# A change to a kernel

A Trainium2 kernel in raw Bass. Each change is traced through the code before it is run; then its result is given, and at the end why.

## The inputs

The reference program's inputs, by name, type and shape:

~~~text
x: float32 [3125, 256]
src: int32 [50000]
dst: int32 [50000]
edge_weight1: float32 [50000, 1]
L0_gnn_mW1: float32 [513, 256]
L0_gnn_mb1: float32 [256]
L0_gnn_ln_g: float32 [256]
L0_gnn_ln_b: float32 [256]
L0_gnn_mW2: float32 [256, 256]
L0_gnn_mb2: float32 [256]
L0_gnn_uW1: float32 [512, 256]
L0_gnn_ub1: float32 [256]
L0_gnn_uW2: float32 [256, 256]
L0_gnn_ub2: float32 [256]
L0_mix_Wqkv: float32 [1536, 256]
L0_mix_Wout: float32 [256, 512]
L0_mix_bout: float32 [256]
L0_ffn_gamma: float32 [256]
L0_ffn_beta: float32 [256]
L0_ffn_Wr: float32 [256, 8]
L0_ffn_br: float32 [8]
L0_ffn_W1: float32 [8, 256, 512]
L0_ffn_b1: float32 [8, 512]
L0_ffn_W2: float32 [8, 512, 256]
L0_ffn_b2: float32 [8, 256]
~~~

## The kernel

This version passes the check below. Parts that the changes do not touch are left out, as marked.

~~~python
import concourse.bass as bass
from concourse import mybir
from contextlib import ExitStack
# ... lines 4 to 9 stand in the diff
ALU = mybir.AluOpType
ACT = mybir.ActivationFunctionType
AX = mybir.AxisListType
# ... lines 13 to 15 left out
class Steps:
    def __init__(self, engine, semaphore):
        self.engine, self.semaphore, self.count, self.turns = engine, semaphore, 0, None
    def did(self, instruction):
        instruction.then_inc(self.semaphore, 1)
        self.count += 1
    def join(self):
        self.engine.wait_ge(self.semaphore, self.count if self.turns is None else self.turns + self.count)
# ... lines 24 to 28 left out
def gps_layer(nc, x, src, dst, edge_weight1, mW1, mb1, ln_g, ln_b, mW2, mb2, uW1, ub1, uW2, ub2,
              Wqkv, Wout, bout, gamma, beta, Wr, br, W1, b1, W2, b2, out):
    N, D = x.shape
    E = src.shape[0]
    NP = 125
    NB = N // NP
    EC = E // NP
    KD = D // 128
    G = 2
    UE = 128 * G
# ... lines 39 to 44 stand in the diff
    PLACES = RUNS * CHUNK
    UNIT_CHUNKS = UE // CHUNK
    UNITS = ((E + NB * GROUPS * (CHUNK - 1)) // CHUNK + NB * (UNIT_CHUNKS - 1)) // UNIT_CHUNKS
    TILES = UNITS * G
    CHUNKS = UNITS * UNIT_CHUNKS
    LOADS = 4
    LT = TILES // LOADS
# ... lines 52 to 55 left out
    NE, _, HID = W1.shape
    HC = HID // 128
    TOPK = 2
# ... lines 59 to 68 stand in the diff
    with ctx:
        def sem(name):
            return ctx.enter_context(nc.semaphore(name))
        base = (nc.sbuf_base + 31) // 32 * 32
        place, size_of, filled, cursor = {}, {}, {}, [base]
        def region(name, size):
            place[name], size_of[name], filled[name] = cursor[0], size, 0
            cursor[0] += (size + 31) // 32 * 32
# ... lines 77 to 83 stand in the diff
        def inside(name, shape, dt, owner):
            t = at(name, shape, dt, owner, filled[owner])
            filled[owner] += nbytes(shape, dt)
            assert filled[owner] <= size_of[owner], (owner, name, filled[owner])
            return t
        NODE = NB * D * 4
# ... lines 90 to 100 left out
        res = at("res_t", [128, NB, D], F32, "res")
        xn = at("xn_t", [128, NB, D], F32, "blocks")
        agg = at("agg_t", [128, NB, D], F32, "blocks")
        xnT = at("xnT_t", [128, NB, KD, 128], F32, "turned")
# ... lines 105 to 110 stand in the diff
            t = at(name, shape, dt, owner, early[0])
            early[0] += nbytes(shape, dt)
            return t
        src_i, dst_i = (first_use(n, [128, EC], I32) for n in ("src_i_t", "dst_i_t"))
        d2_f, src_f, row_f, place_f = (first_use(n, [128, EC], F32) for n in ("d2_f_t", "src_f_t", "row_f_t", "place_f_t"))
# ... lines 116 to 151 stand in the diff
        wout_nat = at("wout_nat_t", [128, KD, NQ], F32, "work", 28672)
        dst_stage = [at(f"dst_stage{i}", [128, D], F32, "work", 1024 * i) for i in range(2)]
        kv_sq = at("kv_sq_t", [128, 2 * NQ], F32, "work", 2048)
# ... lines 155 to 184 left out
        BATCH = 5
# ... lines 186 to 206 left out
        iota = s("iota", [128, 256])
        earlier = s("earlier", [128, 128])
# ... lines 209 to 230 left out
        wmean = at("wmean", [128, KD * 2 * HEADS], F32, "work", 15360)
        lb_bc = at("lb_bc_t", [128, KD, 128], F32, "work", 17408)
        shift = at("shift_t", [128, D], F32, "work", 18432)
# ... lines 234 to 239 stand in the diff
        fence = s("fence", [1, TURN])
        nw_t = s("nw_t", [128, 2, G])
# ... lines 242 to 281 left out
        ps = ctx.enter_context(nc.psum_tensor("ps", [128, 8, 512], F32))
        def bank(b, n=512, rows=128, first=0):
            return ps[0:rows, b, first:first + n]
        edges_in, x_in, mw1_in, bw_in = sem("edges_in"), sem("x_in"), sem("mw1_in"), sem("bw_in")
        wmix_in, small_in, upd_w_in, uw1_in = sem("wmix_in"), sem("small_in"), sem("upd_w_in"), sem("uw1_in")
        zeros_out, recs_in = sem("zeros_out"), sem("recs_in")
        consts, fills, sort_consts = sem("consts"), sem("fills"), sem("sort_consts")
        dve_step, act_step, pool_step = sem("dve_step"), sem("act_step"), sem("pool_step")
# ... lines 290 to 301 stand in the diff
        kv_ps, sq_sb, v_sb, ss_ok, kvsd_ok, kn_ok, dots_ps = (sem(n) for n in (
            "kv_ps", "sq_sb", "v_sb", "ss_ok", "kvsd_ok", "kn_ok", "dots_ps"))
        wrg_ok, router_ps, logit0_ok, hpre_ps, mixed_ps, mixed_ok, hpre_sb = (sem(n) for n in (
            "wrg_ok", "router_ps", "logit0_ok", "hpre_ps", "mixed_ps", "mixed_ok", "hpre_sb"))
        wkv_centered, diag_ok, mixP_ps, mixP_sb, mixG_ps, mixG_sb = (sem(n) for n in (
            "wkv_centered", "diag_ok", "mixP_ps", "mixP_sb", "mixG_ps", "mixG_sb"))
        row_in = [sem(f"row_in{k}") for k in range(TURN)]
        hot_ready, hotT_ps, hotT_sb, pre_ps, pre_sb, msg1_sb, msg1n_sb = (sem(n) for n in (
            "hot_ready", "hotT_ps", "hotT_sb", "pre_ps", "pre_sb", "msg1_sb", "msg1n_sb"))
        hot_weight, rstd_ok, newton_step = sem("hot_weight"), sem("rstd_ok"), sem("newton_step")
        msg1T_ps, msg1T_sb, msg1T_lo_sb, w2_split, msg2_ps, msg2_sb, sum_ps, sum_sb = (sem(n) for n in (
            "msg1T_ps", "msg1T_sb", "msg1T_lo_sb", "w2_split", "msg2_ps", "msg2_sb", "sum_ps", "sum_sb"))
        aggT_ps, aggT_sb, hid_ps, hid_pre, hid_sb, upd_ps, x2_ok = (sem(n) for n in (
            "aggT_ps", "aggT_sb", "hid_ps", "hid_pre", "hid_sb", "upd_ps", "x2_ok"))
        var2_ok, sd2_ok, rstd2_ok, xm_ok, x2T_ps, x2T_sb, logit_ps = (sem(n) for n in (
            "var2_ok", "sd2_ok", "rstd2_ok", "xm_ok", "x2T_ps", "x2T_sb", "logit_ps"))
        gap_ok, exp_ok, hotk_ok, route_ps, tile_ok = (sem(n) for n in (
            "gap_ok", "exp_ok", "hotk_ok", "route_ps", "tile_ok"))
        token_ok, xm_out, total_in, list_ok, list_read, list_ps, rows_ok = (sem(n) for n in (
            "token_ok", "xm_out", "total_in", "list_ok", "list_read", "list_ps", "rows_ok"))
        w1_in, w2_in = sem("w1_in"), sem("w2_in")
        slot_in = [sem(f"slot_in{k}") for k in range(4)]
        added = [sem(f"added{i}") for i in range(2)]
        total_zero, gate_ok, sz_sb = sem("total_zero"), sem("gate_ok"), sem("sz_sb")
        sum_in, sum_ok = [sem(f"sum_in{g}") for g in range(5)], sem("sum_ok")
        sxT_ps, sxT_sb, sh_ps, sh_pre, sh_sb, shT_ps, shT_lead, shT_sb, sy_ps, sy_sb = (sem(n) for n in (
# ... lines 328 to 334 stand in the diff
        LAST = UNITS + 9
        PEEL = (UNITS // TURN - 1) * TURN
# ... lines 337 to 346 left out
        def after(engine, semaphore, count):
            if not isinstance(count, int) or count > 0:
                engine.wait_ge(semaphore, count)
# ... lines 350 to 379 left out
        def _(sp):
            sp.dma_start(src_i[0:NP, :], src.rearrange("(p c) -> p c", p=NP)).then_inc(src_in, 16)
            sp.dma_start(dst_i[0:NP, :], dst.rearrange("(p c) -> p c", p=NP)).then_inc(edges_in, 16)
            sp.dma_start(d2_f[0:NP, :], edge_weight1.rearrange("(p c) a -> p (c a)", p=NP)).then_inc(edges_in, 16)
# ... lines 384 to 390 stand in the diff
            sp.dma_start(bw[0:1, :], mb1.rearrange("(a n) -> a n", a=1)).then_inc(bw_in, 16)
            sp.dma_start(bw[1:2, :], mW1[2 * D:2 * D + 1, :]).then_inc(bw_in, 16)
            sp.dma_start(w2c_raw[:], mW2.rearrange("(k p) n -> p k n", p=128)).then_inc(small_in, 16)
            with nc.allow_non_contiguous_dma("vectors of 256 values, one value a partition"):
                for t, v in ((g_col, ln_g), (b_col, ln_b), (ub1_col, ub1), (gamma_col, gamma), (beta_col, beta)):
                    sp.dma_start(t[:], v.rearrange("(k p) -> p k", p=128)).then_inc(small_in, 16)
                sp.dma_start(mb2_bc[:], mb2.partition_broadcast(128)).then_inc(small_in, 16)
                sp.dma_start(wr_sb[:], Wr.rearrange("(k p) e -> p k e", p=128)).then_inc(small_in, 16)
                sp.dma_start(br_bc[:], br.partition_broadcast(128)).then_inc(small_in, 16)
            sp.dma_start(bias_bc[:], ub2.partition_broadcast(128)).then_inc(upd_w_in, 16)
            sp.dma_start(bout_bc[:], bout.partition_broadcast(128)).then_inc(upd_w_in, 16)
# ... lines 402 to 409 stand in the diff
                  .then_inc(recs_in, 16)
            sp.dma_start(flat(totals[1]).rearrange("p (a b) -> p a b", b=125),
                         zero_chunks[:, 0:125].unsqueeze(1).broadcast_to([128, N * D // 128 // 125, 125]))\
              .then_inc(total_zero, 16)
            for t in range(NB):
                sp.wait_ge(dst_sb, t + 1)
# ... lines 416 to 418 left out
            sp.wait_ge(mixG_sb, KD)
            sp.dma_start(uw1_sb[:], uW1.rearrange("(k p) n -> p k n", p=128)).then_inc(uw1_in, 16)
            sp.wait_ge(pre_ps, UNITS)
            for e in range(NE):
                sp.dma_start(w1_sb[:, e], W1[e].rearrange("(k p) h -> p k h", p=128)).then_inc(w1_in, 16)
# ... lines 424 to 431 left out
            for i in range(2):
                sp.wait_ge(added[i], 8 * SLOT_TILES)
            for g in range(5):
                F = slice(PART * g, PART * (g + 1))
                sp.dma_start(sum_a[:, F], flat(totals[0])[:, F]).then_inc(sum_in[g], 16)
            for g in range(5):
                F = slice(PART * g, PART * (g + 1))
                sp.wait_ge(sum_ok, g + 1)
                sp.dma_start(flat(out)[:, F], sum_a[:, F]).then_inc(stored, 16)
            sp.wait_ge(stored, 80)
        @block.gpsimd
        def _(pool):
            st = Steps(pool, pool_step)
            st.did(pool.iota(iota[:], [[1, 256]], channel_multiplier=0, allow_small_or_imprecise_dtypes=True))
            st.did(pool.memset(ident[:], 0.0))
# ... lines 447 to 452 stand in the diff
            pool.affine_select(out=earlier[:], in_=ones[:], compare_op=ALU.is_gt, fill=0.0, base=0,
                               pattern=[[1, 128]], channel_multiplier=-1).then_inc(consts, 1)
            st.did(pool.affine_select(out=bw_sel[:], in_=ones[0:2, :], compare_op=ALU.is_ge, fill=0.0, base=0,
                                      pattern=[[1, 128]], channel_multiplier=-NP))
            st.join()
            pool.affine_select(out=bw_sel[:], in_=bw_sel[:], compare_op=ALU.is_ge, fill=0.0, base=NP - 1,
                               pattern=[[-1, 128]], channel_multiplier=NP).then_inc(consts, 1)
            pool.memset(eps2_col[:], EPS * EPS).then_inc(consts, 1)
# ... lines 461 to 479 stand in the diff
                               pattern=[[0, GROUPS]], channel_multiplier=1).then_inc(sort_consts, 1)
            pool.iota(run_of[:], [[1, RUN_ROWS]], channel_multiplier=0,
# ... lines 482 to 490 stand in the diff
            for g in range(GROUPS):
                pool.wait_ge(sort_ok, g + 1)
                pool.wait_ge(chunk_ok, g + 1)
                for j in range(RUNS):
# ... lines 495 to 501 stand in the diff
            HALF = TURN // 2
            LATER = 3
# ... lines 504 to 538 left out
            pool.iota(token[:], [[0, TOPK], [1, NB]], base=1, channel_multiplier=NB,
                      allow_small_or_imprecise_dtypes=True).then_inc(token_ok, 1)
            pool.iota(spare_row[:], [[0, 1]], base=N + 1, channel_multiplier=1,
                      allow_small_or_imprecise_dtypes=True).then_inc(token_ok, 1)
# ... lines 543 to 564 left out
                fetch(n + AHEAD)
        @block.tensor
# ... lines 567 to 573 stand in the diff
                    m = turn(bank(4 - 2 * c + q // 4, 128, first=q % 4 * 128), wkv_nat[:, q, c * 128:c * 128 + 128], 128)
                m.then_inc(wT_ps, 1)
            for j in range(QC):
# ... lines 577 to 602 stand in the diff
                              group_d[0:NB + 1, :], start=True, stop=True).then_inc(prep_ps, 1)
                    pe.wait_ge(prep_ok, UNITS_LE_OK)
                    pe.matmul(bank(6, UNITS, rows=1), ones[0:NB, 0:1], unit_le[0:NB, :], start=True, stop=True)\
                      .then_inc(prep_ps, 1)
# ... lines 607 to 625 stand in the diff
            pe.wait_ge(wrg_ok, 1)
            for k in range(KD):
# ... lines 628 to 698 left out
                                  start=(j == 0), stop=(j == QC - 1))
                m.then_inc(mixG_ps, 1)
# ... lines 701 to 710 stand in the diff
            for c, blocks in enumerate(CH):
                t0, nb = blocks[0], len(blocks)
# ... lines 713 to 897 left out
        def stage_dst(act, t):
            act.wait_ge(tab_ps, t + 1)
            if t >= 2:
                act.wait_ge(dst_out[t % 2], 16 * (t // 2))
            act.activation(dst_stage[t % 2][0:NP, :], bank(4 + t % 2, D, rows=NP), ACT.Copy).then_inc(dst_sb, 1)
# ... lines 903 to 908 stand in the diff
            A(wkvT[:, 1, :], ps[:, 2:4, :].rearrange("p a n -> p (a n)"), ACT.Copy).then_inc(wT_sb, 1)
            act.wait_ge(wT_ps, 3)
            A(woutT[:].rearrange("p j n -> p (j n)"), ps[:, 0:2, :].rearrange("p a n -> p (a n)"), ACT.Copy)\
                .then_inc(wT_sb, 1)
            act.wait_ge(sort_consts, N_SORT)
            act.wait_ge(prep_ok, BOUNDS_OK)
# ... lines 915 to 931 stand in the diff
            for t in range(NB):
                act.wait_ge(xnT_ps, t + 1)
                A(xnT[:, t, :, 0:NP], bank(t % 2, KD * NP).rearrange("p (k n) -> p k n", k=KD), ACT.Copy)\
# ... lines 935 to 938 left out
            for t in range(NB):
# ... lines 940 to 943 left out
                A(kv_sq[0:NP, :], ps[0:NP, b:b + 2, :].rearrange("p a n -> p (a n)"), ACT.Square).then_inc(sq_sb, 1)
                if t >= 2:
                    act.wait_ge(dots_ps, t - 1)
                A(v_n[t % 2][0:NP, :], ps[0:NP, b + 1, :], ACT.Copy).then_inc(v_sb, 1)
                act.wait_ge(ss_ok, t + 1)
                A(kv_ss[0:NP, :], kv_ss[0:NP, :], ACT.Sqrt, bias=eps_col[0:NP, :], scale=1.0 / HD).then_inc(kvsd_ok, 1)
# ... lines 950 to 952 left out
            for c in range(KD):
                act.wait_ge(mixG_ps, c + 1)
                A(mixG[:, c, :], bank(2 + c, D), ACT.Copy, scale=1.0 / N).then_inc(mixG_sb, 1)
# ... lines 956 to 963 stand in the diff
                for f in range(KD):
                    m = A(xnT[:, blocks[0]:blocks[0] + len(blocks), f, 0:NP],
# ... lines 966 to 968 left out
            def edge_step(n, k):
                m_ = n - 6
                if here(m_, UNITS):
# ... lines 972 to 974 left out
                    A(msg1T_f[:, k % 2], bank(3 + k % 2, 128, first=SPLIT), ACT.Copy).then_inc(msg1T_sb, 1)
                m_ = n - 5
                kk = (k - 5) % TURN
                if here(m_, UNITS):
                    act.wait_ge(rstd_ok, m_ // 2 + 1 if isinstance(m_, int) else pairs + (k - 5) // 2 + 1)
                    after(act, msg1T_ps, m_ - 1)
                    for j in range(G):
                        m = A(msg1n[:, (k + 1) % 2, j, :], msg1[:, kk, j, :], ACT.Identity,
                              bias=nw_b[:, kk, j:j + 1], scale=nw_y[:, kk, j:j + 1])
# ... lines 984 to 999 left out
            pairs = 0
            for n in range(-1, TURN):
                edge_step(n, n % TURN)
            with act.Fori(1, UNITS // TURN - 1) as i:
                pairs = TURN // 2 * i
# ... lines 1005 to 1041 left out
            def slots_step(n, k):
                m_ = n - 3
                if here(m_, SLOT_TILES):
# ... lines 1045 to 1048 left out
                    A(slot_z[(k + 1) % 2][:], slot_y[(k + 1) % 2][:], ACT.Copy,
                      scale=gate_now[:, (k + 3) % 4:(k + 3) % 4 + 1]).then_inc(sz_sb, 1)
                m_ = n + 1
                if here(m_, SLOT_TILES):
                    act.wait_ge(sxT_ps, m_ + 1)
                    after(act, sh_ps, m_ - 1)
                    for c in range(KD):
                        m = A(slot_xT[(k + 1) % 2][:, c, :], bank(0, 128, first=c * 128), ACT.Identity,
                              bias=beta_col[:, c:c + 1], scale=gamma_col[:, c:c + 1])
# ... lines 1058 to 1081 left out
        def _(dve):
            st = Steps(dve, dve_step)
            def step(ins):
                st.did(ins)
# ... lines 1086 to 1091 stand in the diff
            step(dve.tensor_scalar(row_f[R], row_f[R], ROUND, None, ALU.add))
            step(dve.tensor_scalar(row_f[R], row_f[R], -ROUND, None, ALU.add))
# ... lines 1094 to 1104 stand in the diff
            step(dve.tensor_tensor_scan(cum_f[B], count_f[B], count_f[B], 0.0, ALU.add, ALU.bypass))
            by_group = lambda t: t[B].rearrange("p (g c) -> p g c", c=GC)
            step(dve.tensor_tensor(count_f[B], cum_f[B], count_f[B], ALU.subtract))
# ... lines 1108 to 1111 left out
            dve.tensor_copy(nw_t[B, 0, 0:1], group_k[B, 0:1]).then_inc(prep_ok, 1)
# ... lines 1113 to 1116 left out
            dve.tensor_copy(nw_t[B, 0, 0:1], unit_n[B]).then_inc(prep_ok, 1)
            step(dve.tensor_tensor_scan(first_k[B], group_k[B], group_k[B], 0.0, ALU.add, ALU.bypass))
            step(dve.tensor_tensor(first_k[B], first_k[B], group_k[B], ALU.subtract))
            step(dve.tensor_tensor(group_c[B], group_c[B], first_k[B], ALU.add))
# ... lines 1121 to 1128 stand in the diff
            dve.wait_ge(prep_ps, FIRST_PS)
            units = bank(6, 1, rows=NB + 1, first=EC)
            dve.scalar_tensor_tensor(group_d[C], units.broadcast_to([NB + 1, GROUPS]), float(UNIT_CHUNKS), group_c[C],
# ... lines 1132 to 1171 stand in the diff
            land(GROUPS - 1)
            dve.wait_ge(small_in, 16 * SMALL)
# ... lines 1174 to 1182 left out
            dve.memset(nw_t[:], 0.0).then_inc(wrg_ok, 1)
# ... lines 1184 to 1226 left out
            for t in range(NB):
# ... lines 1228 to 1239 left out
                dve.tensor_tensor(k_n[t % 2][R].rearrange("p (h d) -> p h d", d=HD),
                                  ps[R, b, :].rearrange("p (h d) -> p h d", d=HD),
                                  kv_rs[R].unsqueeze(2).broadcast_to([NP, HEADS, HD]), ALU.mult).then_inc(kn_ok, 1)
# ... lines 1243 to 1246 left out
            st.did(dve.tensor_copy(pair(k_n[0][0:HD, :])[:, :, 0:HD], pair(bank(6, rows=HD))[:, :, 0:HD]))
            st.did(dve.tensor_copy(pair(k_n[0][HD:128, :])[:, :, HD:128], pair(ps[HD:128, 6, :])[:, :, HD:128]))
            st.join()
            dve.memset(agg[:], 0.0).then_inc(diag_ok, 1)
            dve.wait_ge(diag_ok, 1)
            for t in range(NB):
                dve.wait_ge(mixed_ps, t + 1)
                dve.tensor_tensor(res[R, t, :], res[R, t, :], bank(t % 2, D, rows=NP), ALU.add).then_inc(mixed_ok, 1)
            blk = {}
            nw = Steps(dve, newton_step)
# ... lines 1257 to 1283 left out
            def edge_step(n, k, turn_rows):
# ... lines 1285 to 1290 left out
                if here(m_, UNITS):
                    after(dve, sum_ps, m_ - TURN + 1)
                    rows = recs[:, bass.ds(G * m_, G), 1:2]
# ... lines 1294 to 1334 left out
                if k % 2 == 0:
                    rstd_step(13, slot, pair_on)
# ... lines 1337 to 1342 stand in the diff
            dve.wait_ge(table_sb, LOADS)
            for n in range(-1, TURN):
# ... lines 1345 to 1443 left out
            for g in range(KT // BATCH):
                if g >= 2:
                    dve.wait_ge(list_read, g - 1)
                C = slice(BATCH * g, BATCH * g + BATCH)
                wide = lambda v, n: v[R, C].unsqueeze(2).broadcast_to([NP, BATCH, n])
# ... lines 1449 to 1527 left out
~~~

## The check

Each version is built for the chip and then run in the instruction-level simulator with its race detector on. The run must end, and the outputs must be finite and agree with the reference within bounds. A version can fail by a data race, a semaphore race, a deadlock, NaN or inf, wrong values, a read of memory that it has not written, or a refusal by the build. The simulator fills memory that was never written with NaN and refuses most reads of bytes that still belong to an earlier tile.

## Change 1, to the kernel above

~~~diff
--- before.py
+++ after.py
@@ -4,6 +4,7 @@
 F32 = mybir.dt.float32
 F32R = mybir.dt.float32r
 F16 = mybir.dt.float16
+BF16 = mybir.dt.bfloat16
 I32 = mybir.dt.int32
 U32 = mybir.dt.uint32
 U16 = mybir.dt.uint16
@@ -39,6 +40,9 @@
     TURN = 10
     CHUNK = 4
     GC = 25
+    GP = (GC + 1) // 2
+    FIELDS = 3
+    PIECES = 6
     GROUPS = EC // GC
     RUNS = -(-(NP * GC + NB * (CHUNK - 1)) // (CHUNK * 128))
     RUN_ROWS = 128 * RUNS
@@ -59,10 +63,10 @@
     SLOT_TILES = (TOPK * N + NE * 127) // 128
     KT = TOPK * NB
     HR = NP + 2
-    assert EC % GC == 0 and TILES % LOADS == 0 and LT <= 128 and CHUNK * RUN_ROWS <= 4096
+    assert EC % GC == 0 and TILES % LOADS == 0 and LT <= 128 and CHUNK * RUN_ROWS <= 4096 and NP + 2 <= 128
     assert NP * NB == N and NP * EC == E and SLOT_TILES % 2 == 0 and D == 256
     dst_table = nc.dram_tensor("dst_table", [N, D], F32).ap()
-    sorted_edges = nc.dram_tensor("sorted_edges", [2 * CHUNKS + GROUPS * RUN_ROWS, 4 * CHUNK], F32).ap()
+    sorted_edges = nc.dram_tensor("sorted_edges", [2 * CHUNKS + GROUPS * RUN_ROWS, FIELDS * CHUNK], F32).ap()
     xm_table = nc.dram_tensor("xm_table", [N, D], F32).ap()
     totals = [nc.dram_tensor(f"total{i}", [N + 128, D], F32).ap() for i in range(2)]
     ctx = ExitStack()
@@ -77,7 +81,7 @@
         def at(name, shape, dt, owner, byte=0):
             return nc.alloc_sbuf_tensor_at(name, shape, dt, offset=place[owner] + byte)
         def nbytes(shape, dt):
-            n = {F16: 2, U16: 2}.get(dt, 4)
+            n = {F16: 2, BF16: 2, U16: 2}.get(dt, 4)
             for k in shape[1:]:
                 n *= k
             return (n + 31) // 32 * 32
@@ -105,6 +109,7 @@
         src_hi = at("src_hi_t", [128, NB, D], F32R, "src_hi")
         src_lo = at("src_lo_t", [128, NB, D], F32R, "src_lo")
         recs = at("recs_t", [128, TILES, 4], F32, "edges")
+        recs_r = at("recs_r_t", [128, TILES, 4], F32R, "edges")
         onehot = at("onehot_t", [128, NB, EC], F16, "turned")
         early = [0]
         def first_use(name, shape, dt, owner="blocks"):
@@ -116,36 +121,46 @@
         place_i, place_j = (first_use(n, [128, EC], I32) for n in ("place_i_t", "place_j_t"))
         blk_h = first_use("blk_h_t", [128, EC], F16)
         run_of = first_use("run_of_t", [32, RUN_ROWS], F32)
-        reached = first_use("reached_t", [32, 2, RUN_ROWS], F32)
-        zero_chunks = first_use("zero_chunks_t", [128, CHUNKS * 4 * CHUNK // 128 // 8], F32)
+        reached_f = first_use("reached_f_t", [32, RUN_ROWS], F32)
+        reached = first_use("reached_t", [32, 2, RUN_ROWS], BF16)
+        zero_chunks = first_use("zero_chunks_t", [128, CHUNKS * FIELDS * CHUNK // 128 // 8], F32)
         assert early[0] <= NODE
         early[0] = 20000
         count_f, cum_f = (first_use(n, [32, EC], F32, "turned") for n in ("count_f_t", "cum_f_t"))
-        from_f = first_use("from_f_t", [32, EC], F32R, "turned")
+        from_f = first_use("from_f_t", [32, EC], F32, "turned")
+        from_i, from_j = (at(n, [32, EC], I32, "work", 8256 + 1600 * i) for i, n in enumerate(("from_i_t", "from_j_t")))
+        from_h = at("from_h_t", [32, 2, EC], F16, "work", 11456)
         group_n, group_k, group_o, group_d, group_c, first_k = (
             first_use(n, [32, GROUPS], F32, "turned")
             for n in ("group_n_t", "group_k_t", "group_o_t", "group_d_t", "group_c_t", "first_k_t"))
-        group_i = first_use("group_i_t", [32, GROUPS], I32, "turned")
+        group_i, group_j = (first_use(n, [32, GROUPS], I32, "turned") for n in ("group_i_t", "group_j_t"))
+        group_h = first_use("group_h_t", [32, GROUPS, 2], BF16, "turned")
         unit_n = first_use("unit_n_t", [32, 1], F32, "turned")
         unit_i = first_use("unit_i_t", [32, 1], I32, "turned")
         unit_e = first_use("unit_e_t", [32, 1], F32, "turned")
         half_col = first_use("half_col_t", [32, 1], F32, "turned")
         assert early[0] <= NODE
-        earlier_h = at("earlier_h_t", [128, 128], F16, "src_lo")
-        pick_h = at("pick_h_t", [128, 2 * NB - 1], F16, "src_lo", 256)
-        spread_f = at("spread_f_t", [32, NB * NP], F32, "src_hi")
-        spread = at("spread_t", [32, NB * NP], F32R, "src_lo", 384)
-        unit_le = at("unit_le_t", [32, UNITS], F32, "src_lo", 12928)
-        backward = at("backward_t", [32, 32], F32, "src_lo", 13952)
-        assert 2 * NODE >= 2 * GC * 4 * (128 + 4 * PLACES) + GC * 4 * PLACES
-        lane_hot_e = at("lane_hot_e_t", [128, 2, GC, 128], F32R, "src_hi")
-        place_val = at("place_val_t", [128, 2, GC, 4, PLACES], F32R, "src_hi", 2 * GC * 512)
-        place_hot = at("place_hot_t", [128, GC, PLACES], F32, "src_hi", 2 * GC * 512 + 2 * GC * 16 * PLACES)
-        lane_e, place_e, dst_e, row_e = (at(n, [128, EC], F32, "work", 1600 * i)
-                                         for i, n in enumerate(("lane_e_t", "place_e_t", "dst_e_t", "row_e_t")))
-        w_hi_e, w_lo_e = (at(n, [128, EC], F32R, "work", 1600 * (4 + i)) for i, n in enumerate(("w_hi_e_t", "w_lo_e_t")))
-        sort_sb = at("sort_sb_t", [128, GROUPS, RUNS, CHUNK, 4], F32, "edges")
-        table_in = at("table_in_t", [128, LOADS, 512], F32, "work", 20480)
+        earlier_h = at("earlier_h_t", [128, 128], F16, "src_lo", 16384)
+        pick_h = at("pick_h_t", [128, 2 * NB - 1], F16, "src_lo", 16640)
+        unit_le = at("unit_le_t", [32, UNITS], F32, "src_lo", 14336)
+        backward = at("backward_t", [32, 32], F32, "src_lo", 15360)
+        sorting = [0]
+        def sort_use(name, shape, dt):
+            t = at(name, shape, dt, "src_hi", sorting[0])
+            sorting[0] += nbytes(shape, dt)
+            assert sorting[0] <= NODE + 14336
+            return t
+        lane_hot_e = sort_use("lane_hot_e_t", [128, 2, GP, 128, 2], BF16)
+        place_val = sort_use("place_val_t", [128, 2, GP, PIECES, PLACES, 2], BF16)
+        place_hot = sort_use("place_hot_t", [128, GP, PLACES, 2], BF16)
+        part_w = sort_use("part_w_t", [128, 2, PLACES], F32)
+        pairs_f = at("pairs_f_t", [128, 128, 2], F32, "work", 14336)
+        pair_iota = at("pair_iota_t", [128, 128, 2], BF16, "work", 15360)
+        rest_f = at("rest_f_t", [128, EC], F32, "work", 6656)
+        edge_h = at("edge_h_t", [128, PIECES + 2, GROUPS, 2 * GP], BF16, "work")
+        lane_h, place_h, dst_hi_h, dst_lo_h, row_h, w1_h, w2_h, w3_h = (edge_h[:, i] for i in range(PIECES + 2))
+        sort_sb = at("sort_sb_t", [128, GROUPS, RUNS, CHUNK, FIELDS], F32, "edges")
+        table_in = at("table_in_t", [128, LOADS, FIELDS * 128], F32, "work", 20480)
         bias_bc = at("bias_bc_t", [128, D], F32, "work", 32768)
         bout_bc = at("bout_bc_t", [128, D], F32, "work", 33792)
         wkv_nat = at("wkv_nat_t", [128, 2 * QC, D], F32, "work", 20480)
@@ -234,6 +249,7 @@
         beta_bc = at("beta_bc_t", [128, KD, 128], F32, "work", 14336)
         chunk_to = s("chunk_to", [128, GROUPS, RUNS], I32)
         run_row = s("run_row", [128, RUNS])
+        run_to = s("run_to", [128, RUNS])
         token = s("token", [128, TOPK * NB])
         spare_row = s("spare_row", [128, 1])
         stage_idx = s("stage_idx", [128, 2, TURN], I32)
@@ -290,12 +306,13 @@
         wT_ps, wT_sb = sem("wT_ps"), sem("wT_sb")
         src_in, onehot_ok, place_ps, placed, prep_ps, prep_ok = (sem(n) for n in (
             "src_in", "onehot_ok", "place_ps", "placed", "prep_ps", "prep_ok"))
+        from_in = sem("from_in")
         COUNTS_PS, STARTS_PS, FIRST_PS, RUNS_D_PS, UNITS_PS = range(1, 6)
         CHUNKS_OK, UNITS_N_OK, FROM_OK, RUNS_D_OK, UNITS_LE_OK, BOUNDS_OK, UNITS_OK = range(1, 8)
         reached_ok, sort_in, sort_ps, sort_ok, chunk_ps, chunk_ok = (sem(n) for n in (
             "reached_ok", "sort_in", "sort_ps", "sort_ok", "chunk_ps", "chunk_ok"))
         scattered, table_ps = sem("scattered"), sem("table_ps")
-        table_sb = sem("table_sb")
+        table_sb, w_lo_ok = sem("table_sb"), sem("w_lo_ok")
         var_ok, sd_ok, xn_ok, xnT_ps, xnT_sb = sem("var_ok"), sem("sd_ok"), sem("xn_ok"), sem("xnT_ps"), sem("xnT_sb")
         pads_ok, tab_ps, tab_sb, dst_sb = sem("pads_ok"), sem("tab_ps"), sem("tab_sb"), sem("dst_sb")
         dst_out = [sem(f"dst_out{i}") for i in range(2)]
@@ -328,7 +345,8 @@
             "sxT_ps", "sxT_sb", "sh_ps", "sh_pre", "sh_sb", "shT_ps", "shT_lead", "shT_sb", "sy_ps", "sy_sb"))
         w2_lead_ok, w2_rest_ok = sem("w2_lead_ok"), sem("w2_rest_ok")
         stored = sem("stored")
-        N_CONST, N_FILL, N_SORT = 4, 1, 6
+        N_CONST, N_FILL, N_SORT = 4, 1, 5
+        SORT_IN = 2 + PIECES
         N_DST = [(NB + 1) // 2, NB // 2]
         SMALL = 9
         CH = [list(range(t, min(t + 4, NB))) for t in range(0, NB, 4)]
@@ -384,7 +402,6 @@
             sp.dma_start(wkv_nat[:], Wqkv[NQ:3 * NQ, :].rearrange("(q p) c -> p q c", p=128)).then_inc(wmix_in, 16)
             sp.dma_start(wout_nat[:], Wout.rearrange("(o p) f -> p o f", p=128)).then_inc(wmix_in, 16)
             sp.dma_start(wq_nat[:], Wqkv[0:NQ, :].rearrange("(q p) c -> p q c", p=128)).then_inc(wmix_in, 16)
-            sp.dma_start(res[0:NP], x.rearrange("(p t) d -> p t d", p=NP)).then_inc(x_in, 16)
             for k in range(KD):
                 sp.dma_start(mw1_sb[:, k], mW1[0:2 * D, :].rearrange("(a k p) n -> k p a n", a=2, p=128)[k])\
                   .then_inc(mw1_in, 16)
@@ -402,8 +419,10 @@
             sp.dma_start(uw2_sb[:], uW2.rearrange("(k p) n -> p k n", p=128)).then_inc(upd_w_in, 16)
             sp.wait_ge(fills, N_FILL)
             sp.dma_start(sorted_edges[0:CHUNKS].rearrange("(p a b) f -> p a (b f)", p=128, a=8),
-                         zero_chunks[:].unsqueeze(1).broadcast_to([128, 8, CHUNKS * 4 * CHUNK // 128 // 8]))\
+                         zero_chunks[:].unsqueeze(1).broadcast_to([128, 8, CHUNKS * FIELDS * CHUNK // 128 // 8]))\
               .then_inc(zeros_out, 16)
+            sp.wait_ge(from_in, 32)
+            sp.dma_start(res[0:NP], x.rearrange("(p t) d -> p t d", p=NP)).then_inc(x_in, 16)
             def load_table():
                 sp.wait_ge(scattered, 16 * GROUPS * RUNS)
                 sp.dma_start(table_in[0:LT], sorted_edges[0:CHUNKS].rearrange("(g p q) f -> p g (q f)", g=LOADS, p=LT))\
@@ -447,6 +466,7 @@
             st.did(pool.memset(ones[:], 1.0))
             st.did(pool.memset(eps_col[:], EPS))
             pool.memset(zero_chunks[:], 0.0).then_inc(fills, 1)
+            st.did(pool.memset(edge_h[:, :, :, GC:2 * GP], 0.0))
             st.join()
             pool.affine_select(out=ident[:], in_=ident[:], compare_op=ALU.not_equal, fill=1.0, base=0,
                                pattern=[[-1, 128]], channel_multiplier=1).then_inc(consts, 1)
@@ -461,19 +481,18 @@
             one_h = pool.memset(earlier_h[:], 1.0)
             st.did(one_h)
             st.did(pool.memset(pick_h[:], 0.0))
-            st.did(pool.memset(spread_f[:], 1.0))
+            st.did(pool.iota(pairs_f[:], [[1, 128], [0, 2]], channel_multiplier=0,
+                             allow_small_or_imprecise_dtypes=True))
             st.did(pool.memset(half_col[:], 0.5))
             st.did(pool.iota(group_c[:], [[RUN_ROWS, GROUPS]], base=CHUNKS, channel_multiplier=0,
                              allow_small_or_imprecise_dtypes=True))
             st.did(pool.memset(group_k[:], 0.0))
             st.did(pool.memset(unit_n[:], 0.0))
             st.join()
-            pool.affine_select(out=earlier_h[:], in_=earlier_h[:], compare_op=ALU.is_gt, fill=0.0, base=0,
-                               pattern=[[1, 128]], channel_multiplier=-1).then_inc(sort_consts, 1)
+            st.did(pool.affine_select(out=earlier_h[:], in_=earlier_h[:], compare_op=ALU.is_gt, fill=0.0, base=0,
+                                      pattern=[[1, 128]], channel_multiplier=-1))
             pool.affine_select(out=pick_h[:], in_=pick_h[:], compare_op=ALU.not_equal, fill=1.0, base=1 - NB,
                                pattern=[[1, 2 * NB - 1]], channel_multiplier=0).then_inc(sort_consts, 1)
-            st.did(pool.affine_select(out=spread_f[:], in_=spread_f[:], compare_op=ALU.is_ge, fill=0.0, base=0,
-                                      pattern=[[1, NB * NP]], channel_multiplier=-NP))
             st.did(pool.affine_select(out=backward[:], in_=ident[0:32, 0:32], compare_op=ALU.not_equal, fill=-1.0, base=-1,
                                       pattern=[[1, 32]], channel_multiplier=-1))
             pool.affine_select(out=group_c[:], in_=group_c[:], compare_op=ALU.is_ge, fill=0.0, base=-NB,
@@ -482,9 +501,13 @@
                       allow_small_or_imprecise_dtypes=True).then_inc(sort_consts, 1)
             pool.iota(run_row[:], [[128, RUNS]], channel_multiplier=1,
                       allow_small_or_imprecise_dtypes=True).then_inc(sort_consts, 1)
-            st.join()
-            pool.affine_select(out=spread[:], in_=spread_f[:], compare_op=ALU.is_ge, fill=0.0, base=NP - 1,
-                               pattern=[[-1, NB * NP]], channel_multiplier=NP).then_inc(sort_consts, 1)
+            st.did(pool.tensor_copy(pair_iota[:], pairs_f[:]))
+            st.join()
+            st.did(pool.affine_select(out=earlier_h[:], in_=earlier_h[:], compare_op=ALU.is_ge, fill=64.0, base=NP - 1,
+                                      pattern=[[0, 128]], channel_multiplier=-1))
+            st.join()
+            pool.affine_select(out=earlier_h[:], in_=earlier_h[:], compare_op=ALU.is_ge, fill=1.0, base=NP,
+                               pattern=[[0, 128]], channel_multiplier=-1).then_inc(sort_consts, 1)
             def carry_wait(k):
                 st.did(pool.tensor_tensor(fence[:, k:k + 1], eps_col[0:1, :], eps_col[0:1, :], ALU.add))
             pool.wait_ge(zeros_out, 16)
@@ -495,7 +518,7 @@
                     pool.indirect_dma_start(
                         out=sorted_edges, out_offset=bass.IndirectOffsetOnAxis(chunk_to[:, g, j:j + 1], 0),
                         in_=sort_sb[:, g, j].rearrange("p c f -> p (c f)"), in_offset=None).then_inc(scattered, 16)
-            pool.wait_ge(table_sb, LOADS)
+            pool.wait_ge(w_lo_ok, LOADS)
             pool.wait_ge(mixG_sb, KD)
             for i in range(2):
                 pool.wait_ge(dst_out[i], 16 * N_DST[i])
@@ -567,7 +590,19 @@
         def _(pe):
             def turn(out_, in_, rows):
                 return pe.transpose(out_, in_, ident[0:rows, 0:rows])
+            pe.wait_ge(sort_consts, N_SORT)
+            for b in range(NB):
+                pe.wait_ge(onehot_ok, b + 1)
+                m = pe.matmul(bank(6, EC, rows=NB), pick_h[0:NP, NB - 1 - b:2 * NB - 1 - b], onehot[0:NP, b, :],
+                              start=(b == 0), stop=(b == NB - 1))
+            m.then_inc(prep_ps, 1)
             pe.wait_ge(consts, N_CONST)
+            pe.wait_ge(prep_ok, CHUNKS_OK)
+            pe.matmul(bank(7, GROUPS, rows=NB + 1, first=320), earlier[0:NB, 0:NB + 1], group_k[0:NB, :],
+                      start=True, stop=True).then_inc(prep_ps, 1)
+            pe.wait_ge(prep_ok, UNITS_N_OK)
+            pe.matmul(bank(6, 1, rows=NB + 1, first=EC), earlier[0:NB, 0:NB + 1], unit_n[0:NB, :],
+                      start=True, stop=True).then_inc(prep_ps, 1)
             pe.wait_ge(wmix_in, 48)
             for c in range(KD):
                 for q in range(2 * QC):
@@ -577,26 +612,13 @@
                 for o in range(KD):
                     m = turn(bank(j // 2, 128, first=j % 2 * D + o * 128), wout_nat[:, o, j * 128:j * 128 + 128], 128)
             m.then_inc(wT_ps, 1)
-            pe.wait_ge(sort_consts, N_SORT)
-            for b in range(NB):
-                pe.wait_ge(onehot_ok, b + 1)
-                m = pe.matmul(bank(6, EC, rows=NB), pick_h[0:NP, NB - 1 - b:2 * NB - 1 - b], onehot[0:NP, b, :],
-                              start=(b == 0), stop=(b == NB - 1))
-            m.then_inc(prep_ps, 1)
-            pe.wait_ge(prep_ok, CHUNKS_OK)
-            pe.matmul(bank(7, GROUPS, rows=NB + 1, first=320), earlier[0:NB, 0:NB + 1], group_k[0:NB, :],
-                      start=True, stop=True).then_inc(prep_ps, 1)
-            pe.wait_ge(prep_ok, UNITS_N_OK)
-            pe.matmul(bank(6, 1, rows=NB + 1, first=EC), earlier[0:NB, 0:NB + 1], unit_n[0:NB, :],
-                      start=True, stop=True).then_inc(prep_ps, 1)
-            pe.wait_ge(prep_ok, FROM_OK)
+            pe.wait_ge(from_in, 32)
             pe.wait_ge(wT_sb, KD + 1)
             for b in range(NB):
                 if b >= 4:
                     pe.wait_ge(placed, b - 3)
-                pe.matmul(bank(b % 4, EC, rows=NP), earlier_h[0:NP, 0:NP], onehot[0:NP, b, :], start=True, stop=False)
-                pe.matmul(bank(b % 4, EC, rows=NP), spread[0:NB, b * NP:b * NP + NP], from_f[0:NB, :],
-                          start=False, stop=True).then_inc(place_ps, 1)
+                pe.matmul(bank(b % 4, EC, rows=NP), earlier_h[0:HR, 0:NP], onehot[0:HR, b, :], start=True, stop=True)\
+                  .then_inc(place_ps, 1)
                 if b == 3:
                     pe.wait_ge(prep_ok, RUNS_D_OK)
                     pe.matmul(bank(7, GROUPS, rows=NB + 1, first=352), backward[0:NB + 1, 0:NB + 1],
@@ -607,19 +629,19 @@
             pe.wait_ge(placed, NB)
             pe.wait_ge(prep_ok, BOUNDS_OK)
             for g in range(GROUPS):
-                pe.wait_ge(sort_in, 5 * (g + 1))
+                pe.wait_ge(sort_in, SORT_IN * (g + 1))
                 if g >= 2:
                     pe.wait_ge(sort_ok, g - 1)
                     pe.wait_ge(chunk_ok, g - 1)
                 for c in range(GC):
-                    m = pe.matmul(bank(g % 2, 4 * PLACES), lane_hot_e[0:NP, g % 2, c, :],
-                                  place_val[0:NP, g % 2, c].rearrange("p v t -> p (v t)"),
+                    m = pe.matmul(bank(g % 2, PIECES * PLACES), lane_hot_e[0:NP, g % 2, c // 2, :, c % 2],
+                                  place_val[0:NP, g % 2, c // 2].rearrange("p v t b -> p (v t) b")[:, :, c % 2],
                                   start=(c == 0), stop=(c == GC - 1))
                 m.then_inc(sort_ps, 1)
                 pe.wait_ge(reached_ok, g + 1)
                 for j in range(RUNS):
-                    m = pe.matmul(bank(4 + g % 2, 1, first=j), reached[0:NB + 1, g % 2, j * 128:j * 128 + 128],
-                                  group_n[0:NB + 1, g:g + 1], start=True, stop=True)
+                    m = pe.matmul(bank(4 + g % 2, 2, first=2 * j), reached[0:NB + 1, g % 2, j * 128:j * 128 + 128],
+                                  group_h[0:NB + 1, g, :], start=True, stop=True)
                 m.then_inc(chunk_ps, 1)
             pe.wait_ge(sort_ok, GROUPS)
             pe.wait_ge(chunk_ok, GROUPS)
@@ -701,10 +723,10 @@
             pe.wait_ge(recs_in, 16)
             for g in range(LOADS):
                 if g >= 2:
-                    pe.wait_ge(table_sb, g - 1)
-                for v in range(4):
-                    m = turn(bank(6 + g % 2, LT, first=v * LT), table_in[0:LT, g].rearrange("p (e f) -> p f e", f=4)[:, v, :],
-                             LT)
+                    pe.wait_ge(w_lo_ok, g - 1)
+                for v in range(FIELDS):
+                    m = turn(bank(6 + g % 2, LT, first=v * LT),
+                             table_in[0:LT, g].rearrange("p (e f) -> p f e", f=FIELDS)[:, v, :], LT)
                 m.then_inc(table_ps, 1)
             pe.wait_ge(mixG_sb, KD)
             pe.wait_ge(uw1_in, 16)
@@ -903,6 +925,9 @@
         @block.scalar
         def _(act):
             A = act.activation
+            act.wait_ge(prep_ok, FROM_OK)
+            for i in range(2):
+                act.dma_start(onehot[NP + i:NP + i + 1], from_h[0:NB, i, :]).then_inc(from_in, 16)
             act.wait_ge(wT_ps, 1)
             A(wkvT[:, 0, :], ps[:, 4:6, :].rearrange("p a n -> p (a n)"), ACT.Copy).then_inc(wT_sb, 1)
             act.wait_ge(wT_ps, 2)
@@ -915,17 +940,18 @@
             def reach(g):
                 if g >= 2:
                     act.wait_ge(chunk_ps, g - 1)
-                A(reached[0:NB + 1, g % 2], run_of[0:NB + 1], ACT.Sign, bias=group_o[0:NB + 1, g:g + 1]).then_inc(act_step, 1)
+                after(act, reached_ok, g)
+                A(reached_f[0:NB + 1], run_of[0:NB + 1], ACT.Sign, bias=group_o[0:NB + 1, g:g + 1]).then_inc(act_step, 1)
                 act.wait_ge(act_step, g + 1)
-                A(reached[0:NB + 1, g % 2], reached[0:NB + 1, g % 2], ACT.Identity, bias=half_col[0:NB + 1, :], scale=0.5)\
+                A(reached[0:NB + 1, g % 2], reached_f[0:NB + 1], ACT.Identity, bias=half_col[0:NB + 1, :], scale=0.5)\
                     .then_inc(reached_ok, 1)
             reach(0)
             for g in range(GROUPS):
                 if g + 1 < GROUPS:
                     reach(g + 1)
                 act.wait_ge(sort_ps, g + 1)
-                A(sort_sb[:, g].rearrange("p j c f -> p f j c"),
-                  bank(g % 2, 4 * PLACES).rearrange("p (f j c) -> p f j c", f=4, c=CHUNK), ACT.Copy).then_inc(sort_ok, 1)
+                A(sort_sb[:, g, :, :, 1], bank(g % 2, PLACES, first=2 * PLACES).rearrange("p (j c) -> p j c", c=CHUNK),
+                  ACT.Copy).then_inc(sort_ok, 1)
             act.wait_ge(consts, N_CONST)
             act.wait_ge(var_ok, 1)
             A(rstd[0:NP], meanvar[0:NP, :, 1], ACT.Sqrt, bias=eps_col[0:NP, :]).then_inc(sd_ok, 1)
@@ -956,8 +982,10 @@
             act.wait_ge(scattered, 16 * GROUPS * RUNS)
             for g in range(LOADS):
                 act.wait_ge(table_ps, g + 1)
-                A(recs[:, g * LT:g * LT + LT, :].rearrange("p t f -> p f t"),
-                  bank(6 + g % 2, 4 * LT).rearrange("p (f t) -> p f t", f=4), ACT.Copy).then_inc(table_sb, 1)
+                A(recs[:, g * LT:g * LT + LT, 0:2].rearrange("p t f -> p f t"),
+                  bank(6 + g % 2, 2 * LT).rearrange("p (f t) -> p f t", f=2), ACT.Copy)
+                w_hi = recs_r[:, g * LT:g * LT + LT, 2]
+                A(w_hi, bank(6 + g % 2, LT, first=2 * LT), ACT.Copy).then_inc(table_sb, 1)
             act.wait_ge(small_in, 16 * SMALL)
             for c, blocks in enumerate(CH):
                 act.wait_ge(hpre_ps, c + 1)
@@ -1086,6 +1114,8 @@
                 st.join()
             R = slice(0, NP)
             B, C = slice(0, NB), slice(0, NB + 1)
+            by_col = lambda t: t[R].rearrange("p (g c) -> p g c", c=GC)
+            edge = lambda t: t[R, :, 0:GC]
             dve.wait_ge(src_in, 16)
             step(dve.tensor_copy(src_f[R], src_i[R]))
             step(dve.tensor_scalar(row_f[R], src_f[R], 1.0 / NB, 0.5 / NB - 0.5, ALU.mult, ALU.add))
@@ -1094,11 +1124,6 @@
             step(dve.scalar_tensor_tensor(blk_h[R], row_f[R], -float(NB), src_f[R], ALU.mult, ALU.add))
             for b in range(NB):
                 dve.tensor_scalar(onehot[R, b, :], blk_h[R], float(b), None, ALU.is_equal).then_inc(onehot_ok, 1)
-            dve.wait_ge(edges_in, 32)
-            st.did(dve.tensor_copy(dst_e[R], dst_i[R]))
-            st.did(dve.tensor_scalar(row_e[R], row_f[R], 1.0, None, ALU.add))
-            step(dve.tensor_copy(w_hi_e[R], d2_f[R]))
-            st.did(dve.tensor_tensor(w_lo_e[R], d2_f[R], w_hi_e[R].bitcast(F32), ALU.subtract))
             dve.wait_ge(prep_ps, COUNTS_PS)
             dve.wait_ge(sort_consts, N_SORT)
             step(dve.tensor_copy(count_f[B], bank(6, EC, rows=NB)))
@@ -1121,8 +1146,14 @@
             dve.wait_ge(prep_ps, STARTS_PS)
             starts = bank(7, GROUPS, rows=NB + 1, first=320)
             step(dve.scalar_tensor_tensor(group_d[B], starts[B], float(CHUNK), by_group(count_f)[:, :, 0], ALU.mult, ALU.subtract))
-            dve.tensor_tensor(by_group(from_f), by_group(count_f), group_d[B].unsqueeze(2).broadcast_to([NB, GROUPS, GC]),
-                              ALU.add).then_inc(prep_ok, 1)
+            step(dve.tensor_tensor(by_group(from_f), by_group(count_f),
+                                   group_d[B].unsqueeze(2).broadcast_to([NB, GROUPS, GC]), ALU.add))
+            step(dve.tensor_copy(from_i[B], from_f[B]))
+            step(dve.tensor_scalar(from_j[B], from_i[B], 6, None, ALU.logical_shift_right))
+            st.did(dve.tensor_copy(from_h[B, 0], from_j[B]))
+            step(dve.tensor_scalar(from_i[B], from_i[B], 63, None, ALU.bitwise_and))
+            step(dve.tensor_copy(from_h[B, 1], from_i[B]))
+            dve.tensor_copy(nw_t[B, 0, 0:1], from_f[B, 0:1]).then_inc(prep_ok, 1)
             dve.wait_ge(prep_ok, FROM_OK)
             st.did(dve.tensor_scalar(group_o[C], starts, -1.0, 0.5, ALU.mult, ALU.add))
             step(dve.tensor_tensor(group_c[C], group_c[C], starts, ALU.subtract))
@@ -1132,40 +1163,69 @@
                                      ALU.mult, ALU.add).then_inc(prep_ok, 1)
             step(dve.tensor_tensor(unit_e[B], units[B], unit_n[B], ALU.add))
             dve.tensor_scalar(unit_le[B], iota[B, 0:UNITS], unit_e[B], None, ALU.is_ge).then_inc(prep_ok, 1)
+            dve.wait_ge(edges_in, 32)
+            dve.wait_ge(sort_consts, N_SORT)
+            st.did(dve.tensor_scalar(place_i[R], dst_i[R], 63, None, ALU.bitwise_and))
+            st.did(dve.tensor_scalar(place_j[R], dst_i[R], 6, 6, ALU.logical_shift_right, ALU.logical_shift_left))
+            st.did(dve.tensor_copy(edge(w1_h), by_col(d2_f)))
+            st.join()
+            st.did(dve.tensor_copy(edge(dst_lo_h), by_col(place_i)))
+            st.did(dve.tensor_copy(edge(dst_hi_h), by_col(place_j)))
+            st.did(dve.tensor_tensor(by_col(rest_f), by_col(d2_f), edge(w1_h), ALU.subtract))
+            st.did(dve.tensor_scalar(edge(row_h), by_col(row_f), 1.0, None, ALU.add))
+            st.join()
+            step(dve.tensor_copy(edge(w2_h), by_col(rest_f)))
+            step(dve.tensor_tensor(by_col(rest_f), by_col(rest_f), edge(w2_h), ALU.subtract))
+            st.did(dve.tensor_copy(edge(w3_h), by_col(rest_f)))
             for b in range(NB):
                 dve.wait_ge(place_ps, b + 1)
                 after(dve, placed, b)
                 dve.copy_predicated(place_f[R], onehot[R, b, :].bitcast(U16), bank(b % 4, EC, rows=NP)).then_inc(placed, 1)
                 if b == 4:
                     dve.wait_ge(prep_ps, RUNS_D_PS)
-                    step(dve.tensor_copy(group_n[C], bank(7, GROUPS, rows=NB + 1, first=352)))
-                    dve.tensor_copy(nw_t[C, 0, 0:1], group_n[C, 0:1]).then_inc(prep_ok, 1)
+                    step(dve.tensor_copy(group_i[C], bank(7, GROUPS, rows=NB + 1, first=352)))
+                    step(dve.tensor_scalar(group_j[C], group_i[C], 255, None, ALU.bitwise_and))
+                    step(dve.tensor_tensor(group_i[C], group_i[C], group_j[C], ALU.subtract))
+                    st.did(dve.tensor_copy(group_h[C, :, 0], group_i[C]))
+                    step(dve.tensor_copy(group_h[C, :, 1], group_j[C]))
+                    dve.tensor_copy(nw_t[C, 0, 0:1], group_i[C, 0:1]).then_inc(prep_ok, 1)
                     dve.wait_ge(prep_ps, UNITS_PS)
                     step(dve.tensor_scalar(unit_blk[:], bank(6, UNITS, rows=1), float(NB - 1), None, ALU.min))
                     dve.memset(nw_t[:], 1.0).then_inc(prep_ok, 1)
             dve.wait_ge(placed, NB)
             step(dve.tensor_copy(place_i[R], place_f[R]))
             step(dve.tensor_scalar(place_j[R], place_i[R], 2, 127, ALU.logical_shift_right, ALU.bitwise_and))
-            step(dve.tensor_copy(lane_e[R], place_j[R]))
+            step(dve.tensor_copy(edge(lane_h), by_col(place_j)))
             step(dve.tensor_scalar(place_j[R], place_i[R], 9, 2, ALU.logical_shift_right, ALU.logical_shift_left))
             step(dve.tensor_scalar(place_i[R], place_i[R], CHUNK - 1, None, ALU.bitwise_and))
-            step(dve.tensor_tensor(place_e[R], place_i[R], place_j[R], ALU.add))
+            step(dve.tensor_tensor(edge(place_h), by_col(place_i), by_col(place_j), ALU.add))
             def land(g):
+                dve.wait_ge(sort_ps, g + 1)
+                piece = lambda v: bank(g % 2, PLACES, first=v * PLACES)
+                by_chunk = lambda t: t.rearrange("p (j c) -> p j c", c=CHUNK)
+                st.did(dve.tensor_copy(part_w[:, 0], piece(1)))
+                st.did(dve.tensor_copy(part_w[:, 1], piece(4)))
+                st.join()
+                st.did(dve.tensor_tensor(sort_sb[:, g, :, :, 0], by_chunk(piece(0)), by_chunk(part_w[:, 0]), ALU.add))
+                step(dve.tensor_tensor(part_w[:, 1], piece(3), part_w[:, 1], ALU.add))
+                st.did(dve.tensor_tensor(sort_sb[:, g, :, :, 2], by_chunk(piece(5)), by_chunk(part_w[:, 1]), ALU.add))
                 dve.wait_ge(chunk_ps, g + 1)
-                dve.tensor_tensor(chunk_to[:, g], bank(4 + g % 2, RUNS), run_row[:], ALU.add).then_inc(chunk_ok, 1)
+                ends = bank(4 + g % 2, 2 * RUNS).rearrange("p (j h) -> p j h", h=2)
+                st.did(dve.tensor_tensor(run_to[:], ends[:, :, 0], run_row[:], ALU.add))
+                st.join()
+                dve.tensor_tensor(chunk_to[:, g], ends[:, :, 1], run_to[:], ALU.add).then_inc(chunk_ok, 1)
+            st.join()
             for g in range(GROUPS):
                 if g >= 2:
                     dve.wait_ge(sort_ps, g - 1)
-                Q = slice(GC * g, GC * g + GC)
-                wide = lambda v, n: v[R, Q].unsqueeze(2).broadcast_to([NP, GC, n])
-                dve.tensor_tensor(lane_hot_e[R, g % 2], iota[R, 0:128].unsqueeze(1).broadcast_to([NP, GC, 128]),
-                                  wide(lane_e, 128), ALU.is_equal).then_inc(sort_in, 1)
-                after(dve, sort_in, 5 * g)
-                step(dve.tensor_tensor(place_hot[R], iota[R, 0:PLACES].unsqueeze(1).broadcast_to([NP, GC, PLACES]),
-                                       wide(place_e, PLACES), ALU.is_equal))
-                for v, value in enumerate((dst_e, row_e, w_hi_e, w_lo_e)):
-                    value = value if v < 2 else value[:].bitcast(F32)
-                    dve.tensor_tensor(place_val[R, g % 2, :, v], place_hot[R], wide(value, PLACES), ALU.mult)\
+                pairs = lambda v, n: v[R, g].rearrange("p (a b) -> p a b", b=2).unsqueeze(2).broadcast_to([NP, GP, n, 2])
+                iota_of = lambda n: pair_iota[R, 0:n].unsqueeze(1).broadcast_to([NP, GP, n, 2])
+                dve.tensor_tensor(lane_hot_e[R, g % 2], iota_of(128), pairs(lane_h, 128), ALU.is_equal).then_inc(sort_in, 1)
+                after(dve, sort_in, SORT_IN * g)
+                dve.tensor_tensor(place_hot[R], iota_of(PLACES), pairs(place_h, PLACES), ALU.is_equal).then_inc(sort_in, 1)
+                dve.wait_ge(sort_in, SORT_IN * g + 2)
+                for v, value in enumerate((dst_hi_h, dst_lo_h, row_h, w1_h, w2_h, w3_h)):
+                    dve.tensor_tensor(place_val[R, g % 2, :, v], place_hot[R], pairs(value, PLACES), ALU.mult)\
                        .then_inc(sort_in, 1)
                 if g:
                     land(g - 1)
@@ -1337,6 +1397,11 @@
                 if k in (1, 5):
                     load_blocks(mybir.EngineType.DVE, blk, n - 6, k + 3, 4 if k == 1 else 2)
             dve.wait_ge(mixG_sb, KD)
+            for g in range(LOADS):
+                dve.wait_ge(table_sb, g + 1)
+                T = slice(g * LT, g * LT + LT)
+                dve.tensor_tensor(recs_r[:, T, 3], bank(6 + g % 2, LT, first=2 * LT), recs[:, T, 2], ALU.subtract)\
+                   .then_inc(w_lo_ok, 1)
             step(dve.tensor_copy(w2_hi[:], w2c[:]))
             step(dve.tensor_tensor(w2_lo[:], w2c[:], w2_hi[:].bitcast(F32), ALU.subtract))
             dve.tensor_copy(ident_r[:], ident[:]).then_inc(w2_split, 1)
~~~

### Trace

1. The hunks in the diff's order:
   - Header: BF16, GP=13, FIELDS=3, PIECES=6. `sorted_edges` rows go from 16 to 12 floats.
   - Buffers: `recs_r` aliases `recs`. `reached` becomes BF16, with `reached_f` added. `from_i`, `from_j`, `from_h`, `edge_h`, `rest_f`, `pairs_f` and `pair_iota` go in `work`. `group_h` and `group_j` go in `turned`. Sort tiles are re-laid in `src_hi`/`src_lo`.
   - Semaphores: `from_in` and `w_lo_ok` are new. N_SORT is 5 and SORT_IN is 8.
   - SP: the `res` load moves behind `from_in`.
   - Pool: new `earlier_h` selects, `pair_iota`, padding memset. It now waits on `w_lo_ok`.
   - PE: prep matmuls move ahead of the weight transposes. `place` becomes one matmul of HR=127 rows. Sort uses 6 pieces. The table loop waits on `w_lo_ok`.
   - ACT: two DMAs into `onehot` rows 125 and 126, a smaller sort evacuation, split `recs` copies.
   - DVE: piece construction, `land`, and a new `w_lo_ok` loop.

2. Sizes. The old `work` offsets of 1600 give EC=400, so GROUPS=16. The old `spread` gap (384 to 12928) fits NB=25. Then RUNS=7, PLACES=28, RUN_ROWS=896, UNITS=224, TILES=448, LT=112, LOADS=4, CHUNKS=14336 and NODE=25600.
   - `blocks`: 13600 through `blk_h`, then 3584+3584+3584+672, which is 25024 ≤ 25600.
   - `turned`: 20000+4800+384+128+64+128 = 25504 ≤ 25600.
   - Sort tiles: 13312+17472+1472+224 = 32480, reaching byte 6880 of `src_lo`, below `unit_le` at 14336.
   - `work`: `edge_h` 0–6656, `rest_f` to 8256, `from_i`/`from_j` to 11456, `from_h` to 13056, `pairs_f` 14336–15360, `pair_iota` to 15872. These are disjoint from one another. The overlaps with `beta_bc` and `wmean` depend on left-out writers.

3. Do the constants match their increments? `sort_consts`: `pick_h`, `group_c`, `run_of`, `run_row` and the last `earlier_h` select make 5. `sort_in` per group: `lane_hot_e`, `place_hot` and six `place_val` make 8 = SORT_IN. Both close.

4. Is `earlier_h` right? The first select keeps 1 where column > partition. The second, NP-1-p >= 0, fills 64 for p >= 125. The third, NP-p >= 0, fills 1 for p >= 126. So row 125 is 64 and row 126 is 1. The DMA puts `from_h[0:NB, 0]` (value >> 6) in row 125 and `from_h[0:NB, 1]` (value & 63) in row 126. The sum rebuilds `from_f`, and every piece is exact in F16. PE waits `from_in` 32, the full count of both DMAs, before any `place` matmul. Source [25,400] and destination [1,25,400] hold equal element counts; the Trainium skill does not say how the builder compares them.

5. Does the new early ordering hang? DVE issues `onehot`; PE sums counts and signals COUNTS_PS; DVE gives CHUNKS_OK and UNITS_N_OK before it waits STARTS_PS; PE answers with STARTS and FIRST. DVE gives FROM_OK and ACT starts the DMAs. SP waits `from_in` only after issuing the edge and weight loads that this chain needs. PE's transposes need `wmix_in`, issued earlier on SP. No cycle here.

6. Are the values exact? `dst_hi` is a multiple of 64 up to 3072, which fits BF16's 8 significant bits. Three BF16 pieces cover an FP32 weight. `group_h` splits into a multiple of 256 and a remainder below 256. The pad column 25 of `edge_h` is zeroed by Pool, joined before N_SORT is complete, and DVE waits N_SORT. The matmul uses c = 0..24. These close.

7. Sort evacuation. For group g, ACT waits `sort_ps` g+1 and reads `bank(g % 2, PLACES, first=2 * PLACES)`. `land(g)` on DVE waits the same count and reads pieces 0, 1, 3, 4 and 5 of that bank. Nothing orders these two reads. The Trainium skill's PSUM page says that two engines reading one bank and quadrant at once collide on the chip. Whether the simulator's detector reports read against read is not shown, so this stays a possible fault. Reuse is covered: at g=2 PE waits `sort_ok` 1 and `chunk_ok` 1, and `chunk_to` comes after `st.join()` over the `sort_sb` writes.

8. Table loop, PE side. After `m.then_inc(mixG_ps, 1)` PE waits `recs_in`. Trips g=0 and g=1 fill banks 6 and 7, giving `table_ps` 2. At g=2 the line is `pe.wait_ge(w_lo_ok, g - 1)`, a wait for 1. Formerly this was `table_sb`, raised by ACT. Who raises `w_lo_ok`, and from where in its program?

9. Only DVE raises it, in the loop placed after `dve.wait_ge(mixG_sb, KD)`, which follows the definition of `edge_step`. Earlier in DVE's program stands:
   `for t in range(NB): dve.wait_ge(mixed_ps, t + 1)` with the addition into `res`. All 25 `mixed_ps` counts must therefore arrive before DVE reaches its first `w_lo_ok` increment.

10. Where does PE raise `mixed_ps`? The matmul lines are left out. `mixG` is the D by D matrix that ACT copies with scale 1/N after `mixG_ps`, and the update added to `res` as `mixed` is D wide per block, as a product with `mixG` would be. PE's printed `pe.wait_ge(mixG_sb, KD)` stands after the table loop, before `for c, blocks in enumerate(CH)`. Between `mixG_ps` and the table loop no matmul stands. So, on this reading of the names, the `mixed` products come after the table loop.

11. Following it: ACT copies g=0 and g=1 (`table_sb` 2) and waits `table_ps` 3. PE stands at g=2 waiting `w_lo_ok` 1. DVE stands at `mixed_ps` 1, which PE has not issued. Pool waits `w_lo_ok` 4. SP cannot supply either count. The cycle is PE → DVE → PE. The old wait escaped it because ACT frees the banks without needing `mixed_ps`.

12. Could `mixed` run earlier, in the left-out PE lines before `mixG_ps`? It would then not use `mixG`, and no other use of `mixG` is printed. DVE's redundant-looking `mixG_sb` wait after the `mixed` loop is weak evidence for that, yet PE's own wait placement speaks against it.

13. Weighing: the shared-bank reads of step 7 come earlier in time but rest on whether read pairs are reported. The cycle of steps 8 to 11 holds on every schedule if `mixed` uses `mixG`. The forecast is a hang at the third table load, with PE waiting on `w_lo_ok` and DVE on `mixed_ps`.

Verdict before the run: it deadlocks (chance of passing: 14 in 100).

### Result

The version failed with a data race.

~~~text
PsumBankConflict: PSUM bank conflict (core 0): Activation READ(ps) and the earlier DVE READ(ps) both use PSUM bank 0, partitions 0-31, and nothing orders them: the earlier instruction is DVE instruction #126 and engine Activation is only synchronized with DVE instructions through #116.
Prior Instruction I-8218 : DVE TensorCopy out=[dt.float32@part_w_t_97_set+28:[[56, 128], [1, 28]]] in=[dt.float32@ps_set+112:[[4096, 128], [1, 28]]]  update:S[dve_step]++1
Current Instruction I-6575 : ACT Activation wait:S[sort_ps]>=1 out=[dt.float32@sort_sb_t_102_set+1:[[1344, 128], [3, 28]]] in=[dt.float32@ps_set+56:[[4096, 128], [1, 28]], 0, 1, 0] func=ActivationFunctionType.Copy  update:S[sort_ok]++1
~~~

## Why change 1 failed

Another version passed the same check. Against the failing version (the hunks that bear on the fault; 4 others are left out):

~~~diff
--- before.py
+++ after.py
@@ -153,7 +152,8 @@
         lane_hot_e = sort_use("lane_hot_e_t", [128, 2, GP, 128, 2], BF16)
         place_val = sort_use("place_val_t", [128, 2, GP, PIECES, PLACES, 2], BF16)
         place_hot = sort_use("place_hot_t", [128, GP, PLACES, 2], BF16)
-        part_w = sort_use("part_w_t", [128, 2, PLACES], F32)
+        part_w = sort_use("part_w_t", [128, PLACES], F32)
+        pieces = sort_use("pieces_t", [128, 2, PIECES, PLACES], F32)
         pairs_f = at("pairs_f_t", [128, 128, 2], F32, "work", 14336)
         pair_iota = at("pair_iota_t", [128, 128, 2], BF16, "work", 15360)
         rest_f = at("rest_f_t", [128, EC], F32, "work", 6656)
@@ -950,6 +950,8 @@
                 if g + 1 < GROUPS:
                     reach(g + 1)
                 act.wait_ge(sort_ps, g + 1)
+                after(act, chunk_ok, g - 1)
+                A(pieces[:, g % 2].rearrange("p v t -> p (v t)"), bank(g % 2, PIECES * PLACES), ACT.Copy)
                 A(sort_sb[:, g, :, :, 1], bank(g % 2, PLACES, first=2 * PLACES).rearrange("p (j c) -> p j c", c=CHUNK),
                   ACT.Copy).then_inc(sort_ok, 1)
             act.wait_ge(consts, N_CONST)
@@ -1200,15 +1202,12 @@
             step(dve.tensor_scalar(place_i[R], place_i[R], CHUNK - 1, None, ALU.bitwise_and))
             step(dve.tensor_tensor(edge(place_h), by_col(place_i), by_col(place_j), ALU.add))
             def land(g):
-                dve.wait_ge(sort_ps, g + 1)
-                piece = lambda v: bank(g % 2, PLACES, first=v * PLACES)
-                by_chunk = lambda t: t.rearrange("p (j c) -> p j c", c=CHUNK)
-                st.did(dve.tensor_copy(part_w[:, 0], piece(1)))
-                st.did(dve.tensor_copy(part_w[:, 1], piece(4)))
-                st.join()
-                st.did(dve.tensor_tensor(sort_sb[:, g, :, :, 0], by_chunk(piece(0)), by_chunk(part_w[:, 0]), ALU.add))
-                step(dve.tensor_tensor(part_w[:, 1], piece(3), part_w[:, 1], ALU.add))
-                st.did(dve.tensor_tensor(sort_sb[:, g, :, :, 2], by_chunk(piece(5)), by_chunk(part_w[:, 1]), ALU.add))
+                dve.wait_ge(sort_ok, g + 1)
+                piece = lambda v: pieces[:, g % 2, v].rearrange("p (j c) -> p j c", c=CHUNK)
+                st.did(dve.tensor_tensor(sort_sb[:, g, :, :, 0], piece(0), piece(1), ALU.add))
+                step(dve.tensor_tensor(part_w[:].rearrange("p (j c) -> p j c", c=CHUNK), piece(3), piece(4), ALU.add))
+                st.did(dve.tensor_tensor(sort_sb[:, g, :, :, 2], part_w[:].rearrange("p (j c) -> p j c", c=CHUNK),
+                                         piece(5), ALU.add))
                 dve.wait_ge(chunk_ps, g + 1)
                 ends = bank(4 + g % 2, 2 * RUNS).rearrange("p (j h) -> p j h", h=2)
                 st.did(dve.tensor_tensor(run_to[:], ends[:, :, 0], run_row[:], ALU.add))
~~~

`land(0)` on DVE waits `sort_ps` 1 and runs `dve.tensor_copy(part_w[:, 1], piece(4))`. ACT waits the same `sort_ps` 1 and reads `bank(g % 2, PLACES, first=2 * PLACES)`.

With PLACES=28, piece 4 starts at element 112 and piece 2 at 56. These are the offsets `ps_set+112` (I-8218) and `ps_set+56` (I-6575), both in bank 0. The common wait orders each engine after PE, not after the other; ACT knows DVE only through #116, and the copy is #126. Different columns do not help.

The deciding rule, in the message and in the Trainium skill's PSUM page, is that two engines may not access one bank and quadrant unordered, read against read included. The unchanged kernel was protected because ACT alone evacuated all four fields.

The repair cures it. ACT copies the whole result with `A(pieces[:, g % 2]...`, and `land` waits `sort_ok` and reads `pieces` in SBUF, so DVE no longer reads that bank. `after(act, chunk_ok, g - 1)` guards reuse of the two `pieces` slots.

A chip would be harmed when the reads overlap: the page measures `PSUM_COLLISION` and mostly wrong data for ScalarE-read with VectorE-read. That run on a chip is not run here.

The trace in hindsight. Step 7 found the exact pair of readers and said "Nothing orders these two reads", then left it because "Whether the simulator's detector reports read against read is not shown". The PSUM page counts reads against reads, so the step should have ended as a fault. Step 13 then set the hang above it, though the sort loop precedes the table loop on PE, ACT and DVE, so the conflict is met first.

The cycle of steps 8 to 11 is not run. The printed hunks of the passing version do not show where its `w_lo_ok` loop stands, and where PE raises `mixed_ps` is not printed either, so the cycle stays likely and no more. The recounted sizes in step 2 and the counts in step 3 hold.

To carry over. When a change splits a PSUM result between ACT and DVE, check that one engine's read is ordered after the other's; a shared wait on the matmul does not do this, and disjoint columns of a bank still conflict even for two reads.
